# A change to a kernel

A Trainium2 kernel in raw Bass. Each change is traced through the code before it is run; then its result is given, and at the end why.

## The inputs

From the reference program:

~~~python
kernel_name = 'mk_vit_tower_postln_d4_tok_img256_r4_822c09'
~~~

The reference program's inputs, by name, type and shape:

~~~text
x: float32 [16, 3, 96, 96]
L0_tok_W: float32 [64, 768]
L0_tok_b: float32 [64]
L0_attn_ln_w: float32 [64]
L0_attn_ln_b: float32 [64]
L0_attn_Wu: float32 [64, 128]
L0_attn_bu: float32 [128]
L0_attn_Wv: float32 [64, 128]
L0_attn_bv: float32 [128]
L0_attn_Wbase: float32 [64, 128]
L0_attn_bbase: float32 [128]
L0_attn_q_w: float32 [1, 128]
L0_attn_q_b: float32 [1, 128]
L0_attn_k_w: float32 [1, 128]
L0_attn_k_b: float32 [1, 128]
L0_attn_w_rel: float32 [2047]
L0_attn_Wo: float32 [128, 64]
L0_attn_bo: float32 [64]
L0_ffn_gate_w: float32 [64, 8]
L0_ffn_gate_b: float32 [8]
L0_ffn_w1: float32 [8, 64, 256]
L0_ffn_b1: float32 [8, 256]
L0_ffn_w2: float32 [8, 256, 64]
L0_ffn_b2: float32 [8, 64]
L1_attn_nu_log: float32 [64]
L1_attn_theta_log: float32 [64]
L1_attn_gamma_log: float32 [64]
L1_attn_B_re: float32 [64, 64]
L1_attn_B_im: float32 [64, 64]
L1_attn_C_re: float32 [64, 64]
L1_attn_C_im: float32 [64, 64]
L1_ffn_router_w: float32 [8, 64]
L1_ffn_w1: float32 [8, 64, 64]
L1_ffn_b1: float32 [8, 64]
L1_ffn_w2: float32 [8, 64, 64]
L1_ffn_b2: float32 [8, 64]
L2_attn_Wq: float32 [64, 64]
L2_attn_Wk: float32 [64, 64]
L2_attn_Wv: float32 [64, 64]
L2_attn_Wo: float32 [64, 64]
L2_ffn_gamma: float32 [64]
L2_ffn_beta: float32 [64]
L2_ffn_Wr: float32 [64, 8]
L2_ffn_br: float32 [8]
L2_ffn_W1: float32 [8, 64, 128]
L2_ffn_b1: float32 [8, 128]
L2_ffn_W2: float32 [8, 128, 64]
L2_ffn_b2: float32 [8, 64]
L3_attn_W: float32 [64, 64]
L3_ffn_W1: float32 [64, 256]
L3_ffn_b1: float32 [256]
L3_ffn_Wg: float32 [256, 8]
L3_ffn_bg: float32 [8]
L3_ffn_Wd: float32 [8, 256, 64]
L3_ffn_bd: float32 [8, 64]
~~~

## The kernel

This version passes the check below. Parts that the changes do not touch are left out, as marked.

~~~python
from contextlib import ExitStack
import numpy as np
import concourse.bass as bass
from concourse import mybir
ALU = mybir.AluOpType
ACT = mybir.ActivationFunctionType
AX = mybir.AxisListType.X
F32 = mybir.dt.float32
BF16 = mybir.dt.bfloat16
I32 = mybir.dt.int32
P = 128
IMAGES, SIDE, PATCH, CHANNELS = 16, 96, 16, 3
POS = (SIDE // PATCH) ** 2
TOK = IMAGES * POS
D = 64
HALF = TOK // 2
TT, NT = 96, HALF // 96
PER = IMAGES // 2
IN_K = CHANNELS * PATCH * PATCH // P
E = 8
CAP = -(-5 * TOK // (4 * E))
MPE = 1024
HEADS, DH, TOP = 4, 16, 8
SPAD = 40
QT = 5
FT = 5
NEG = -1.0e30
EPS = 1e-5
FMAX = 3.4028234e38
PI = float(np.pi)
WIDTHS = [
# ... lines 32 to 45 left out
OFF = {}
# ... lines 47 to 50 left out
WCOLS = _at
GROUPS = {"tok": ("tok_w", "gamma_log"), "a0": ("bu", "bo_row"), "f0": ("gate_w", "w1_0"), "f0b": ("w2_0", "w2_0"),
          "cen": ("lru_c1", "b2_2"), "r1": ("lru_b1", "w1_1"), "r2": ("wq2", "w1_2"), "r3": ("W3", "Wd")}
CONST_WIDTHS = [("ident", P), ("ident2", P), ("centre", P), ("mean", 2), ("rope_c", POS), ("rope_s", POS), ("sign", 1),
                ("first", E)]
COFF = {}
_at = 0
for _name, _w in CONST_WIDTHS:
    COFF[_name] = (_at, _at + _w)
    _at += _w
CCOLS = _at
BCONST_WIDTHS = [("ones_tri", 2 * TT), ("ident", P), ("id2", D), ("selk", QT * P)]
BOFF = {}
_at = 0
for _name, _w in BCONST_WIDTHS:
    BOFF[_name] = (_at, _at + _w)
    _at += _w
BCOLS = _at
SEL1, SEL2 = 2 * E * P, E * P
SEMS = """tok_w const bconst sels maskk patch0 patch1 patch2 patch3 patch4 patch5
w_a0 w_f0 w_f0b w_cen w_r1 w_r2 w_r3
rows_c wo_c cen_c rows_zero still topped replaced filled idrep
acc sq xc var ve rs bc hp xn
dve_step act_step pool_step
lru_exp lru_ang lru_sin lru_tab
proj_base proj_base_sw proj_v proj_u silu_base silu_v silu_u rope_in q_ready k_ready qk_done kern_ready ctx_done uc_ready
logits exp_in exp_out onehot counted comb_split comb_turned comb_t ctf_ready gates z_done act_out gated y_done
guard_read guarded
lru_u lru_w
k_done q_done v2_done q_hi q_parts k_parts k_bounce k_bcast v2_ready score_mm score_red exp2_in exp2_out
prob2 prob2_t prob2_copied ctx2_done ctx2_ready
x3_done x3_ready s3_done h3_t h3_copied exp3_in exp3_out p3_ready p3_t p3_copied
h3_ready y3_done comb3_done g3_turned g3_ready hres
ln_stat ln_aggr stored""".split()
def tower(nc, patches, weights, consts, bconsts, sels, maskk, scratch, out):
    with ExitStack() as ctx:
        def sb(name, shape, dt=F32):
            return ctx.enter_context(nc.sbuf_tensor(name, shape, dt))
        S = {n: ctx.enter_context(nc.semaphore(n)) for n in SEMS}
        X = sb("patch_sb", [P, IN_K, TOK])
        WT = sb("weights_sb", [P, WCOLS])
        CT = sb("consts_sb", [P, CCOLS])
        BT = sb("bconsts_sb", [P, BCOLS], BF16)
        SL = sb("selectors", [P, SEL1 + SEL2], BF16)
        def w(name, rows=P, r0=0):
            a, b = OFF[name]
            return WT[r0:r0 + rows, a:b]
        def c(name, rows=P, r0=0):
            a, b = COFF[name]
            return CT[r0:r0 + rows, a:b]
        def cb(name, rows=P, r0=0):
            a, b = BOFF[name]
            return BT[r0:r0 + rows, a:b]
        HP = sb("h", [P, HALF])
        XN = sb("xn", [P, HALF])
        XC = sb("centred", [P, HALF])
        SQ = sb("squares", [P, HALF])
        VE = sb("var_eps", [TT, 4 * NT])
        RS = sb("rstd", [TT, 4 * NT])
# ... lines 110 to 113 left out
        V = sb("v_sb", [P, 8, P])
        QP, QS, KP, KS = (sb(n, [P, TOK]) for n in ("qp", "qs", "kp", "ks"))
        QF, KF = sb("q_rot", [P, TOK]), sb("k_rot", [P, TOK])
        ST, KT = sb("s_biased", [P, 8, POS]), sb("kernel_T", [P, 8, POS])
        UC = sb("u_ctx", [P, TOK])
# ... lines 119 to 126 left out
        CTF = sb("combine_parts_T32", [P, HALF])
        idle_in = sb("idle_operand", [P, 512], BF16)
        RING, GRING = 8, 4
        HR = sb("hidden", [P, RING, 2, HALF])
        HG = sb("hidden_gated", [P, GRING, 2, HALF])
        RY = sb("guard_y", [P, HALF])
# ... lines 133 to 138 left out
        Cin, Sin, Cout, Sout = (sb(n, [P, POS]) for n in ("rot_in_c", "rot_in_s", "rot_out_c", "rot_out_s"))
        rr = sb("decay", [P, TOK])
        ua, ub = sb("lru_ua", [P, TOK]), sb("lru_ub", [P, TOK])
        wst = sb("lru_state", [P, TOK])
        WC, WS = sb("lru_wc", [P, TOK]), sb("lru_ws", [P, TOK])
        QA = sb("q_parts12", [P, QT * P], BF16)
        QB = sb("q_part3_sel", [P, QT * P], BF16)
        q2b = sb("q2_tmp", [D, QT * P], BF16)
        qres = sb("q_rest", [P, QT * P])
        KB = sb("k_parts_img", [P, POS * D], BF16)
        k1f = sb("k_rest", [TT, NT * P])
        kp3 = sb("k_parts_tok", [TT, 3, NT * P], BF16)
        SC = sb("scores", [P, QT, HEADS, SPAD])
        REP = sb("scores_rest", [P, QT, HEADS, SPAD])
        PR = sb("probs", [P, QT, HEADS, 64])
        top = sb("top8", [P, QT, HEADS, 8])
        d20 = [sb(f"row_stat{i}", [P, QT * HEADS]) for i in range(2)]
        PT = sb("probs_T", [P, 2, QT * P])
        VB = sb("v_blockdiag", [P, 2, IMAGES, 2 * DH])
        CX = sb("ctx2_sb", [P, HALF])
        XT = sb("x3_T", [P, HALF])
        E3 = sb("exp3_sb", [P, 8, POS])
        S3 = sb("s3_sb", [P, 8, POS])
        r3 = [sb(f"row3_{i}", [P, 8]) for i in range(3)]
        ET = sb("probs3_T", [POS, 8, P])
        HB = sb("h_by_image", [POS, PER, P])
        HH = HR[:, 0:2, :, :].rearrange("p c h n -> p c (h n)")
        G3 = sb("gates3_T", [E, FT, P])
        YM = X[:, :, :].rearrange("p k t -> p (k t)")[:, 0:FT * E * D].rearrange("p (i e d) -> p i e d", e=E, d=D)
        YR = sb("y3_sum", [P, FT, D])
        R = sb("residual", [P, FT, D])
        stat = sb("ln_stat_sb", [P, FT, 6])
        mv = sb("ln_mean_var", [P, FT, 2])
        O = sb("out_sb", [P, FT, D])
        warm = sb("table_warm", [1, 1])
        PS = ctx.enter_context(nc.psum_tensor("ps", [P, 8, 512], F32))
        ZA, ZB, G, YB, MB = 0, 2, 4, 6, 7
        def two(bank, rows=P, r0=0):
            return PS[r0:r0 + rows, bank:bank + 2, 0:HALF]
        def flat2(bank, n, rows=P):
            return PS[0:rows, bank:bank + 2, :].rearrange("p b f -> p (b f)")[:, 0:n]
        def halves(ap):
            return ap.rearrange("p (h n) -> p h n", h=2)
        psY = PS[:, YB, 0:HALF]
        psVar = PS[0:TT, G, 0:2 * NT]
        psBC = PS[:, G + 1, 0:HALF]
        psBC2 = PS[:, G, 0:HALF]
        psL = PS[0:TT, MB, 0:2 * NT * E].rearrange("p (i e) -> p i e", e=E)
        psN = PS[0:TT, MB, 64:64 + 2 * NT * E].rearrange("p (i e) -> p i e", e=E)
        psCT = PS[0:6 * E, MB, 128:128 + HALF // 2].bitcast(BF16)
        def cols(t):
            return slice(t * TT, (t + 1) * TT)
        def rows(h):
            return slice(h * 64, h * 64 + 64)
        def img(b):
            return (b % 2) * 64, b // 2
        FFN = {0: (2 * E, lambda ch: ch // 2), 1: (E // 2, lambda ch: ch), 2: (E, lambda ch: ch)}
        BASE = {0: 0, 1: 2 * E, 2: 2 * E + E // 2}
        GBASE = {0: 0, 1: E, 2: E + E // 2}
        CHUNKS = 2 * E + E // 2 + E
        block = ctx.enter_context(nc.Block())
        @block.sync
        def _(sp):
            def load(group, sem):
                a, b = OFF[GROUPS[group][0]][0], OFF[GROUPS[group][1]][1]
                sp.dma_start(WT[:, a:b], weights[:, a:b]).then_inc(S[sem], 16)
            load("tok", "tok_w")
            for k in range(IN_K):
                sp.dma_start(X[:, k, :], patches[k]).then_inc(S[f"patch{k}"], 16)
            sp.dma_start(CT[:, :], consts).then_inc(S["const"], 16)
            load("a0", "w_a0")
            load("f0", "w_f0")
            sp.dma_start(BT[:, :], bconsts).then_inc(S["bconst"], 16)
            sp.wait_ge(S["rows_zero"], 3)
            sp.dma_start(SL[0:6 * E, :], sels).then_inc(S["sels"], 16)
            load("f0b", "w_f0b")
# ... lines 215 to 227 left out
            for i in range(4):
                at = (i // 2) * HALF + (i % 2) * P
                sp.dma_start(out[at:at + P, :], O[:, i, :]).then_inc(S["stored"], 16)
            for h in range(2):
                sp.dma_start(out[h * HALF + 2 * P:(h + 1) * HALF, :], O[32 * h:32 * h + 32, 4, :]).then_inc(S["stored"], 16)
            sp.wait_ge(S["stored"], 6 * 16)
        @block.gpsimd
        def _(pool):
            steps = [0]
            def link(ins):
                steps[0] += 1
                ins.then_inc(S["pool_step"], 1)
                pool.wait_ge(S["pool_step"], steps[0])
            def rstd(k):
                pool.wait_ge(S["ve"], k + 1)
                n = 4 * NT if k == 5 else 2 * NT
                pool.tensor_tensor(RS[:, 0:n], VE[:, 0:n], mhalf[0:TT, 0:n], ALU.pow).then_inc(S["rs"], 1)
            def gates32(n):
                pool.wait_ge(S["comb_t"], n + 1)
                pool.tensor_copy(CTF[0:6 * E, :], CT3[0:6 * E, :]).then_inc(S["ctf_ready"], 1)
# ... lines 248 to 251 left out
            for n, (t, value) in enumerate(fills):
                pool.memset(t, value).then_inc(S["filled"], 1)
            pool.wait_ge(S["filled"], len(fills))
            pool.wait_ge(S["lru_exp"], 2)
            link(pool.tensor_scalar(par[:, 4:5], par[:, 2:3], 1.0 / (2 * PI), None, ALU.mult))
# ... lines 257 to 268 left out
            pool.tensor_copy(KB[0:64, :].rearrange("p (s e) -> p s e", s=POS),
                             cb("id2", 64).unsqueeze(1).to_broadcast([64, POS, D])).then_inc(S["idrep"], 1)
            pool.wait_ge(S["idrep"], 1)
            pool.tensor_copy(QB[64:120, :], cb("selk", 56, 64)).then_inc(S["idrep"], 1)
            pool.wait_ge(S["idrep"], 2)
            rstd(1)
            gates32(0)
# ... lines 276 to 278 left out
            link(pool.tensor_scalar(tt1[:, 0:1], par[:, 6:7], par[:, 6:7], -2.0, ALU.mult, ALU.mult))
            link(pool.tensor_scalar(ck[:, 1:2], tt1[:, 0:1], 1.0, None, ALU.add))
            known = 1
            while known < POS - 1:
                n = min(known, POS - 1 - known)
                cz, sz = ck[:, known:known + 1], sk[:, known:known + 1]
                cj, sj = ck[:, 1:n + 1], sk[:, 1:n + 1]
                new = slice(known + 1, known + n + 1)
                link(pool.tensor_scalar(tt1[:, 0:n], sj, sz, None, ALU.mult))
                link(pool.tensor_scalar(tt2[:, 0:n], sj, cz, None, ALU.mult))
                link(pool.tensor_scalar(ck[:, new], cj, cz, None, ALU.mult))
                link(pool.tensor_scalar(sk[:, new], cj, sz, None, ALU.mult))
                link(pool.tensor_tensor(ck[:, new], ck[:, new], tt1[:, 0:n], ALU.subtract))
                link(pool.tensor_tensor(sk[:, new], sk[:, new], tt2[:, 0:n], ALU.add))
                known += n
            pool.tensor_scalar(Cin[:, :], ck[:, :], par[:, 3:4], None, ALU.mult).then_inc(S["lru_tab"], 1)
            pool.tensor_scalar(Sin[:, :], sk[:, :], par[:, 3:4], c("sign"), ALU.mult, ALU.mult).then_inc(S["lru_tab"], 1)
            pool.tensor_scalar(Cout[:, :], ck[:, :], c("sign"), None, ALU.mult).then_inc(S["lru_tab"], 1)
            pool.tensor_scalar(Sout[:, :], sk[:, :], -1.0, None, ALU.mult).then_inc(S["lru_tab"], 1)
            rstd(2)
            rstd(3)
            gates32(1)
            rstd(4)
            rstd(5)
            gates32(2)
            rstd(6)
            rstd(7)
            pool.wait_ge(S["ve"], 9)
            pool.tensor_tensor(m6[5][:, 0:FT], m6[4][:, 0:FT], mhalf[:, 0:FT], ALU.pow).then_inc(S["rs"], 1)
        @block.tensor
        def _(pe):
            mm = pe.matmul
            def idle(n, bank):
                for _ in range(n):
                    mm(PS[:, bank, :], idle_in[:, 0:P], idle_in[:, :], start=True, stop=True)
            def variance(k):
                idle(1, ZA)
                pe.wait_ge(S["sq"], k + 1)
                for t in range(NT):
                    last = mm(psVar[:, 2 * t:2 * t + 2], SQ[:, cols(t)], c("mean"), start=True, stop=True)
                last.then_inc(S["var"], 1)
            def broadcast(dst, at):
                for t in range(NT):
                    for h in range(2):
                        last = mm(dst[rows(h), cols(t)], RS[:, at + 2 * t + h:at + 2 * t + h + 1].to_broadcast([TT, D]),
                                  c("ident", TT)[:, 0:TT], start=True, stop=True)
                last.then_inc(S["bc"], 1)
            def spread(k):
                idle(4, ZA)
                pe.wait_ge(S["rs"], k + 1)
                broadcast(psBC, 0)
                idle(2, ZA)
            def residual(name, stop=False):
                mm(psY, c(name), HP[:, :], start=True, stop=stop, skip_group_check=True)
            def logits(n, src, weight):
                for t in range(NT):
                    last = mm(PS[0:TT, MB, 2 * E * t:2 * E * (t + 1)], src[:, cols(t)], w(weight), start=True, stop=True)
                last.then_inc(S["logits"], 1)
            def ffn(n, src):
# ... lines 338 to 341 left out
                def up(ch):
                    z = ZA if ch % 2 == 0 else ZB
                    if ch >= 2:
                        pe.wait_ge(S["act_out"], BASE[n] + ch - 1)
                    for h in range(2):
                        last = mm(PS[:, z + h, 0:HALF], w1[rows(h), ch, :], src[rows(h), :], start=True, stop=True)
                    last.then_inc(S["z_done"], 1)
                def gate(g, before):
                    for h in range(2):
                        if before > 0:
                            pe.wait_ge(S["gated"], 2 * (BASE[n] + before - 1) + h + 1)
                        mm(PS[:, G + h, 0:HALF], sel[:, g, h, :], CT3[:, :], start=True, stop=True)\
                            .then_inc(S["gates"], 1)
                def down(ch):
                    pe.wait_ge(S["gated"], 2 * (BASE[n] + ch) + 2)
                    for h in range(2):
                        last = mm(PS[rows(h), YB, 0:HALF], w2[:, ch, :], HG[:, ch % GRING, h, :],
                                  start=False, stop=(ch == chunks - 1), skip_group_check=True)
                    last.then_inc(S["y_done"], 1)
# ... lines 361 to 395 left out
                down(chunks - 1)
            pe.wait_ge(S["still"], 1)
            pe.wait_ge(S["rows_c"], 2)
            pe.wait_ge(S["filled"], 1)
            mm(psY, w("tok_b_row", 1), ones[0:1, :], start=True, stop=False, skip_group_check=True)
            tokw = w("tok_w").rearrange("p (k d) -> p k d", k=IN_K)
# ... lines 402 to 447 left out
            pe.wait_ge(S["silu_u"], 1)
            pe.wait_ge(S["wo_c"], 1)
            pe.wait_ge(S["hp"], 1)
            residual("ident")
# ... lines 452 to 473 left out
            for bank, name in ((ZA, "lru_b1"), (ZB, "lru_b2")):
                for h in range(2):
                    last = mm(PS[:, bank + h, 0:HALF], w(name)[rows(h), :], HP[rows(h), :], start=True, stop=True)
                last.then_inc(S["lru_u"], 1)
            pe.wait_ge(S["cen_c"], 1)
            residual("ident")
            idle(9, MB)
# ... lines 481 to 496 left out
            for t in range(NT):
                last = mm(PS[0:TT, ZA, t * P:(t + 1) * P], HP[:, cols(t)], w("wk"), start=True, stop=True)
            last.then_inc(S["k_done"], 1)
            for h in range(2):
                last = mm(PS[:, ZB + h, 0:HALF], w("wq2")[rows(h), :],
                          HP[rows(h), :].rearrange("p (b n) -> p n b", n=POS), start=True, stop=True)
            last.then_inc(S["q_done"], 1)
            for b8 in range(PER):
                for hp in range(2):
                    for h in range(2):
                        last = mm(PS[hp * 64:hp * 64 + POS, G + h, b8 * 32:(b8 + 1) * 32],
                                  HP[rows(h), b8 * POS:(b8 + 1) * POS],
                                  w("wv2")[rows(h), hp * 32:(hp + 1) * 32], start=True, stop=True)
            last.then_inc(S["v2_done"], 1)
            residual("ident")
            idle(8, MB)
            pe.wait_ge(S["q_parts"], 3)
            idle(4, MB)
            pe.wait_ge(S["idrep"], 2)
            pe.wait_ge(S["maskk"], 16)
            pe.wait_ge(S["k_bcast"], 16)
            n = 0
            for j in range(QT):
                for g in range(j + 1):
                    keys = min(8, POS - 8 * g)
                    if n >= 4:
                        pe.wait_ge(S["score_red"], n - 3)
                    k2 = 120 if g == j else 112
                    mm(PS[:, n % 4, 0:keys * D].rearrange("p (s e) -> p s e", e=D), QA[:, j * P:(j + 1) * P],
                       cb("id2").unsqueeze(1).to_broadcast([P, keys, D]), start=True, stop=False)
                    mm(PS[:, n % 4, 0:keys * D], QB[0:k2, j * P:(j + 1) * P],
                       KB[0:k2, g * 8 * D:(g * 8 + keys) * D], start=False, stop=True).then_inc(S["score_mm"], 1)
                    n += 1
            pe.wait_ge(S["score_red"], n)
            idle(7, MB)
            pe.wait_ge(S["topped"], QT * HEADS)
            idle(7, MB)
            pe.wait_ge(S["replaced"], QT * HEADS)
            idle(7, MB)
            pe.wait_ge(S["exp2_in"], 1)
            idle(4, MB)
            pe.wait_ge(S["exp2_out"], 1)
            idle(7, MB)
            pe.wait_ge(S["prob2"], 1)
            for pair in range(2):
                z = flat2(ZA if pair == 0 else ZB, QT * P)
                for j in range(QT):
                    last = pe.transpose(z[:, j * P:(j + 1) * P],
                                        PR[:, j, 2 * pair:2 * pair + 2, :].rearrange("p h s -> p (h s)"), c("ident"))
                last.then_inc(S["prob2_t"], 1)
            pe.wait_ge(S["prob2_copied"], 2)
            pe.wait_ge(S["v2_ready"], 4)
            for b8 in range(PER):
                for pair in range(2):
                    for h in range(2):
                        src = PT[:, pair, :].rearrange("p (j h n b) -> p h b j n", j=QT, h=2, b=8)
                        last = mm(PS[h * 64 + pair * 32:h * 64 + pair * 32 + 32, MB, b8 * SPAD:(b8 + 1) * SPAD]
                                  .rearrange("p (j n) -> p j n", j=QT),
                                  VB[:, pair, h * PER + b8, :], src[:, h, b8], start=True, stop=True)
            last.then_inc(S["ctx2_done"], 1)
            idle(2, ZA)
            pe.wait_ge(S["ctx2_ready"], 1)
            mm(psY, w("wo2"), CX[:, :], start=False, stop=True, skip_group_check=True).then_inc(S["acc"], 1)
            variance(5)
            pe.wait_ge(S["rs"], 6)
            broadcast(psBC2, 2 * NT)
            spread(5)
            pe.wait_ge(S["xn"], 2)
# ... lines 565 to 570 left out
            pe.wait_ge(S["hp"], 7)
            mm(PS[:, ZB, 0:HALF], w("W3"), HP[:, :], start=True, stop=True).then_inc(S["x3_done"], 1)
            for b8 in range(PER):
                last = pe.transpose(PS[0:POS, G + b8 // 4, (b8 % 4) * P:(b8 % 4 + 1) * P],
                                    HP[:, b8 * POS:(b8 + 1) * POS], c("ident"))
            last.then_inc(S["h3_t"], 1)
            residual("ident")
# ... lines 578 to 609 left out
            def tok3(i, ch):
                return HH[:, ch, i * P:min(TOK, (i + 1) * P)]
            def n3(i):
                return P if i < 4 else 64
# ... lines 614 to 644 left out
        def _(act):
            steps = [0]
            def link(ins):
                steps[0] += 1
                ins.then_inc(S["act_step"], 1)
                act.wait_ge(S["act_step"], steps[0])
            def square(k, sem, count):
                act.wait_ge(S[sem], count)
                act.activation(SQ[:, :], psY, ACT.Square).then_inc(S["sq"], 1)
            def table(func):
                act.activation(warm[:, :], warm[:, :], func)
            def hidden(n, func, chunk):
                for ch in chunk:
                    at = BASE[n] + ch
                    act.wait_ge(S["z_done"], at + 1)
                    if at >= RING:
                        act.wait_ge(S["gated"], 2 * (at - RING) + 2)
                    act.activation(HR[:, at % RING, :, :], two(ZA if ch % 2 == 0 else ZB), func,
                                   bias=w(f"b1_{n}")[:, ch:ch + 1]).then_inc(S["act_out"], 1)
            act.wait_ge(S["tok_w"], 16)
            link(act.activation(par[:, 0:1], w("nu"), ACT.Exp))
            link(act.activation(par[:, 1:2], par[:, 0:1], ACT.Exp, scale=-1.0))
            act.activation(par[:, 2:3], w("theta"), ACT.Exp).then_inc(S["lru_exp"], 1)
            act.activation(par[:, 3:4], w("gamma_log"), ACT.Exp).then_inc(S["lru_exp"], 1)
            act.wait_ge(S["lru_ang"], 1)
            act.activation(par[:, 5:6], par[:, 4:5], ACT.Sin).then_inc(S["lru_sin"], 1)
            act.activation(par[:, 6:7], par[:, 4:5], ACT.Sin, scale=0.5).then_inc(S["lru_sin"], 1)
            act.wait_ge(S["filled"], 6)
            table(ACT.Silu)
            square(0, "acc", 1)
            act.wait_ge(S["w_a0"], 16)
            act.wait_ge(S["proj_base"], 1)
            act.activation(halves(B1[:, :]), two(ZA), ACT.Silu, bias=w("bbase")).then_inc(S["silu_base"], 1)
            act.wait_ge(S["proj_base_sw"], 1)
            act.activation(halves(B2[:, :]), two(G), ACT.Silu, bias=w("bbase_sw")).then_inc(S["silu_base"], 1)
# ... lines 680 to 683 left out
            act.wait_ge(S["proj_v"], 1)
            act.activation(V[:, :, :].rearrange("p q e -> p (q e)"), flat2(ZB, 8 * P), ACT.Silu)\
               .then_inc(S["silu_v"], 1)
            act.wait_ge(S["proj_u"], 1)
            act.activation(halves(U[:, :]), two(YB), ACT.Silu, bias=w("bu")).then_inc(S["silu_u"], 1)
            table(ACT.Exp)
            square(1, "acc", 2)
            act.wait_ge(S["exp_in"], 1)
            act.activation(ex[0:TT, :, :], t8[0][0:TT, :, :], ACT.Exp).then_inc(S["exp_out"], 1)
            act.wait_ge(S["w_f0"], 16)
            hidden(0, ACT.Relu, range(2 * E))
            table(ACT.Gelu)
            square(2, "acc", 3)
            square(3, "acc", 4)
            act.wait_ge(S["w_r1"], 16)
            hidden(1, ACT.Gelu, range(1))
            act.wait_ge(S["exp_in"], 2)
            act.activation(m6[2][0:TT, :], m6[1][0:TT, :], ACT.Tanh, scale=0.5).then_inc(S["exp_out"], 1)
            hidden(1, ACT.Gelu, range(1, E // 2))
            table(ACT.Exp)
            square(4, "y_done", BASE[2])
            act.wait_ge(S["v2_done"], 1)
            for hp in range(2):
                for h in range(2):
                    act.activation(VB[hp * 64:hp * 64 + POS, :, h * PER:(h + 1) * PER, hp * DH:(hp + 1) * DH],
                                   PS[hp * 64:hp * 64 + POS, G + h, 0:256].rearrange("p (b a d) -> p a b d", a=2, d=DH),
                                   ACT.Copy).then_inc(S["v2_ready"], 1)
            act.wait_ge(S["exp2_in"], 1)
            act.activation(SC[:, :, :, :], SC[:, :, :, :], ACT.Exp).then_inc(S["exp2_out"], 1)
            table(ACT.Gelu)
            act.wait_ge(S["prob2_t"], 2)
            act.activation(PT[:, 1, :], flat2(ZB, QT * P), ACT.Copy).then_inc(S["prob2_copied"], 1)
            act.wait_ge(S["ctx2_done"], 1)
            act.activation(CX[:, :].rearrange("p (b n) -> p b n", n=POS),
                           PS[:, MB, 0:PER * SPAD].rearrange("p (b n) -> p b n", n=SPAD)[:, :, 0:POS],
                           ACT.Copy).then_inc(S["ctx2_ready"], 1)
            square(5, "acc", 5)
            act.wait_ge(S["w_r2"], 16)
            hidden(2, ACT.Gelu, range(1))
            act.wait_ge(S["exp_in"], 3)
            act.activation(m6[2][0:TT, :], m6[1][0:TT, :], ACT.Tanh, scale=0.5).then_inc(S["exp_out"], 1)
            hidden(2, ACT.Gelu, range(1, E))
            table(ACT.Exp)
            square(6, "y_done", CHUNKS)
            act.wait_ge(S["x3_done"], 1)
            act.activation(XT[:, :], PS[:, ZB, 0:HALF], ACT.Copy).then_inc(S["x3_ready"], 1)
            act.wait_ge(S["h3_t"], 1)
            act.activation(HB[:, :, :].rearrange("p b d -> p (b d)"), flat2(G, PER * P, POS), ACT.Copy)\
               .then_inc(S["h3_copied"], 1)
            act.wait_ge(S["exp3_in"], 1)
            act.activation(E3[:, :, :], S3[:, :, :], ACT.Exp, scale=float(D) ** -0.5).then_inc(S["exp3_out"], 1)
            table(ACT.Gelu)
            act.wait_ge(S["p3_t"], 1)
            act.activation(ET[:, :, :].rearrange("p q t -> p (q t)"), flat2(ZB, 8 * P, POS), ACT.Copy)\
               .then_inc(S["p3_copied"], 1)
            square(7, "acc", 6)
# ... lines 740 to 746 left out
            act.wait_ge(S["exp_in"], 4)
            act.activation(ex[:, 0:FT, :], t8[0][:, 0:FT, :], ACT.Exp).then_inc(S["exp_out"], 1)
            act.wait_ge(S["g3_turned"], 1)
            act.activation(G3[:, 0:4, :].rearrange("p i t -> p (i t)"), PS[0:E, MB, 0:512], ACT.Copy)\
               .then_inc(S["g3_ready"], 1)
            act.wait_ge(S["g3_turned"], 2)
            act.activation(G3[:, 4, 0:64], PS[0:E, MB, 0:64], ACT.Copy).then_inc(S["g3_ready"], 1)
        @block.vector
        def _(dve):
            steps = [0]
            def step(ins):
                steps[0] += 1
                ins.then_inc(S["dve_step"], 1)
            def sync():
                dve.wait_ge(S["dve_step"], steps[0])
            def link(ins):
                step(ins)
                sync()
            def centre_rows(a, parts, groups, sem):
                x = WT[0:parts, a:a + groups * D].rearrange("p (g d) -> p g d", d=D)
                link(dve.tensor_reduce(csum[0:parts, 0:groups], x, AX, ALU.add))
                sums = csum[0:parts, 0:groups].unsqueeze(2).to_broadcast([parts, groups, D])
                dve.scalar_tensor_tensor(x, sums, -1.0 / D, x, ALU.mult, ALU.add).then_inc(S[sem], 1)
            def variance(k):
                dve.wait_ge(S["sq"], k + 1)
                dve.tensor_copy(XC[:, :], psY).then_inc(S["xc"], 1)
                dve.wait_ge(S["var"], k + 1)
                if k == 5:
                    step(dve.tensor_scalar(VE[:, 2 * NT:4 * NT], psVar, 1.0 + EPS, EPS * EPS, ALU.mult, ALU.add))
                    sync()
                dve.tensor_scalar(VE[:, 0:2 * NT], psVar, EPS, None, ALU.add).then_inc(S["ve"], 1)
            def normalise(k, dst, sem):
                dve.wait_ge(S["bc"], k + 1 if k < 5 else k + 2)
                dve.tensor_tensor(dst, XC[:, :], psBC, ALU.mult).then_inc(S[sem], 1)
            def col(x, p, n):
                return x[0:p, 0:n].unsqueeze(2).to_broadcast([p, n, E])
            def t_(x, p, n):
                return x[0:p, 0:n, :]
            def top_first(dst, score, best, tmp, mxi, p, n):
                link(dve.tensor_tensor(t_(tmp, p, n), t_(score, p, n), col(best, p, n), ALU.is_equal))
                link(dve.tensor_tensor(t_(tmp, p, n), t_(tmp, p, n),
                                       c("first", p).unsqueeze(1).to_broadcast([p, n, E]), ALU.mult))
                link(dve.tensor_reduce(mxi[0:p, 0:n], t_(tmp, p, n), AX, ALU.max))
                link(dve.tensor_tensor(t_(dst, p, n), t_(tmp, p, n), col(mxi, p, n), ALU.is_equal))
            def split_gates(n):
                link(dve.tensor_copy(comb3[:, :, 0:E], comb[0:TT, :, :]))
                link(dve.tensor_tensor(t8[1][0:TT, :, :], comb[0:TT, :, :], comb3[:, :, 0:E], ALU.subtract))
                link(dve.tensor_copy(comb3[:, :, E:2 * E], t8[1][0:TT, :, :]))
                dve.tensor_tensor(comb3[:, :, 2 * E:3 * E], t8[1][0:TT, :, :], comb3[:, :, E:2 * E],
                                  ALU.subtract).then_inc(S["comb_split"], 1)
                dve.wait_ge(S["comb_turned"], n + 1)
                dve.tensor_copy(CT3[0:6 * E, :], psCT).then_inc(S["comb_t"], 1)
            def top2(n):
# ... lines 800 to 803 left out
                link(dve.tensor_reduce(m6[4][0:p, :], lg[0:p, :, :], AX, ALU.max))
                dve.tensor_tensor(m6[1][0:p, :], m6[4][0:p, :], m6[0][0:p, :], ALU.subtract).then_inc(S["exp_in"], 1)
                top_first(t8[3], lg, m6[4], t8[1], m6[3], p, k)
                dve.wait_ge(S["exp_out"], n + 1)
# ... lines 808 to 813 left out
            def gate_hidden(n):
                chunks, gate_of = FFN[n]
                for ch in range(chunks):
                    at = BASE[n] + ch
                    dve.wait_ge(S["act_out"], at + 1)
                    if at >= GRING:
                        dve.wait_ge(S["y_done"], at - GRING + 1)
                    for h in range(2):
                        dve.wait_ge(S["gates"], 2 * (GBASE[n] + gate_of(ch)) + h + 1)
                        dve.tensor_tensor(HG[:, at % GRING, h, :], HR[:, at % RING, h, :], PS[:, G + h, 0:HALF], ALU.mult)\
                           .then_inc(S["gated"], 1)
            dve.memset(idle_in[:, :], 0.0).then_inc(S["still"], 1)
            dve.memset(SL[:, :], 0.0).then_inc(S["rows_zero"], 1)
            dve.memset(CT3[:, :], 0.0).then_inc(S["rows_zero"], 1)
            dve.memset(CTF[:, :], 0.0).then_inc(S["rows_zero"], 1)
            dve.wait_ge(S["tok_w"], 16)
            centre_rows(OFF["tok_w"][0], P, IN_K, "rows_c")
            dve.wait_ge(S["rows_c"], 1)
            centre_rows(OFF["tok_b_row"][0], 1, 2, "rows_c")
            variance(0)
# ... lines 834 to 836 left out
            dve.wait_ge(S["hp"], 1)
            dve.tensor_scalar(XN[:, :], QF[:, 0:HALF], w("ln_w"), w("ln_b"), ALU.mult, ALU.add).then_inc(S["xn"], 1)
            dve.wait_ge(S["w_a0"], 16)
            centre_rows(OFF["Wo"][0], P, 1, "dve_step")
# ... lines 841 to 845 left out
            def imgs(x):
                return x[:, :].rearrange("p (b n) -> p b n", b=IMAGES)
            def parity(x):
                return x[:, :].rearrange("p (q a n) -> p a q n", a=2, n=POS)
# ... lines 850 to 852 left out
            link(dve.tensor_tensor(imgs(QS), imgs(QS), tab_s, ALU.mult))
            dve.tensor_tensor(QF[:, :], QP[:, :], QS[:, :], ALU.add).then_inc(S["q_ready"], 1)
            dve.wait_ge(S["rope_in"], 3)
            step(dve.tensor_tensor(imgs(KP), imgs(KP), tab_c, ALU.mult))
            dve.wait_ge(S["rope_in"], 4)
            link(dve.tensor_tensor(imgs(KS), imgs(KS), tab_s, ALU.mult))
            dve.tensor_tensor(KF[:, :], KP[:, :], KS[:, :], ALU.add).then_inc(S["k_ready"], 1)
            dve.wait_ge(S["qk_done"], 1)
            s8 = PS[:, ZA, 0:8 * POS].rearrange("p (q m) -> p q m", q=8)
# ... lines 862 to 871 left out
            def router(n, scaled):
                p, k = TT, 2 * NT
                dve.wait_ge(S["logits"], n + 1)
                if scaled is not None:
                    dve.wait_ge(S["rs"], scaled + 1)
                    link(dve.tensor_tensor(lg[0:p, :, :], psL, col(RS, p, k), ALU.mult))
                if n == 0:
                    link(dve.tensor_tensor(lg[0:p, :, :], lg[0:p, :, :],
                                           w("gb0", p).unsqueeze(1).to_broadcast([p, k, E]), ALU.add))
                if n == 2:
                    link(dve.tensor_tensor(lg[0:p, :, :], psL,
                                           w("br", p).unsqueeze(1).to_broadcast([p, k, E]), ALU.add))
# ... lines 884 to 912 left out
            def by_image(ap):
                return ap[:, :].rearrange("p (h b n) -> p h b n", h=2, b=8)
            def over_images(tab):
                return tab[:, :].unsqueeze(1).unsqueeze(1).to_broadcast([P, 2, 8, POS])
# ... lines 917 to 931 left out
            dve.wait_ge(S["k_done"], 1)
            psK = PS[0:TT, ZA, 0:NT * P].rearrange("p (t h e) -> p h t e", t=NT, h=2)
            def by_half(x):
                return x.rearrange("p (h t e) -> p h t e", h=2, t=NT)
            dve.tensor_copy(by_half(kp3[:, 0, :]), psK).then_inc(S["k_parts"], 1)
            dve.wait_ge(S["k_parts"], 1)
            link(dve.tensor_tensor(by_half(k1f[:, :]), psK, by_half(kp3[:, 0, :]), ALU.subtract))
            dve.tensor_copy(kp3[:, 1, :], k1f[:, :]).then_inc(S["k_parts"], 1)
            dve.wait_ge(S["k_parts"], 2)
            dve.tensor_tensor(kp3[:, 2, :], k1f[:, :], kp3[:, 1, :], ALU.subtract).then_inc(S["k_parts"], 1)
            def slots(x, r0=0, n=P):
                return x[r0:r0 + n, :].rearrange("p (j h r) -> p h j r", j=QT, h=2)
            dve.wait_ge(S["q_done"], 1)
            psQ = PS[:, ZB:ZB + 2, 0:320].rearrange("p h (j r) -> p h j r", j=QT)
            dve.tensor_copy(slots(QA), psQ).then_inc(S["q_hi"], 1)
            dve.wait_ge(S["q_hi"], 1)
            link(dve.tensor_tensor(slots(qres), psQ, slots(QA), ALU.subtract))
            dve.tensor_copy(QA[64:128, :], qres[64:128, :]).then_inc(S["q_parts"], 1)
            dve.wait_ge(S["q_parts"], 1)
            dve.tensor_copy(q2b[:, :], qres[0:64, :]).then_inc(S["q_parts"], 1)
            dve.wait_ge(S["q_parts"], 2)
            dve.tensor_tensor(QB[0:64, :], qres[0:64, :], q2b[:, :], ALU.subtract).then_inc(S["q_parts"], 1)
            n = 0
            for j in range(QT):
                for g in range(j + 1):
                    keys = min(8, POS - 8 * g)
                    dve.wait_ge(S["score_mm"], n + 1)
                    dve.tensor_reduce(SC[:, j, :, 8 * g:8 * g + keys].rearrange("p h s -> p s h"),
                                      PS[:, n % 4, 0:keys * D].rearrange("p (s h d) -> p s h d", h=HEADS, d=DH),
                                      AX, ALU.max).then_inc(S["score_red"], 1)
                    n += 1
            dve.wait_ge(S["score_red"], n)
            for j in range(QT):
                for h in range(HEADS):
                    dve.max(top[:, j, h, :], SC[:, j, h, :]).then_inc(S["topped"], 1)
            dve.wait_ge(S["topped"], QT * HEADS)
            for j in range(QT):
                for h in range(HEADS):
                    dve.match_replace(REP[:, j, h, :], top[:, j, h, :], SC[:, j, h, :], 3 * NEG)\
                        .then_inc(S["replaced"], 1)
            dve.wait_ge(S["replaced"], QT * HEADS)
            sc20 = SC[:, :, :, :].rearrange("p j h s -> p (j h) s")
            rep20 = REP[:, :, :, :].rearrange("p j h s -> p (j h) s")
            pr20 = PR[:, :, :, 0:SPAD].rearrange("p j h s -> p (j h) s")
            def row20(x):
                return x.unsqueeze(2).to_broadcast([P, QT * HEADS, SPAD])
            link(dve.tensor_tensor(rep20, sc20, rep20, ALU.not_equal))
            dve.tensor_tensor(sc20, sc20, row20(top[:, :, :, 0].rearrange("p j h -> p (j h)")), ALU.subtract)\
               .then_inc(S["exp2_in"], 1)
            dve.wait_ge(S["exp2_out"], 1)
            link(dve.tensor_tensor(pr20, sc20, rep20, ALU.mult))
            link(dve.tensor_reduce(d20[0][:, :], pr20, AX, ALU.add))
            link(dve.reciprocal(d20[1][:, :], d20[0][:, :]))
            dve.tensor_tensor(pr20, pr20, row20(d20[1][:, :]), ALU.mult).then_inc(S["prob2"], 1)
            dve.wait_ge(S["prob2_t"], 1)
            dve.tensor_copy(PT[:, 0, :], flat2(ZA, QT * P)).then_inc(S["prob2_copied"], 1)
            variance(5)
            dve.wait_ge(S["bc"], 6)
            link(dve.tensor_tensor(XN[:, :], XC[:, :], psBC2, ALU.mult))
            dve.tensor_scalar(XN[:, :], XN[:, :], w("gam2"), w("bet2"), ALU.mult, ALU.add).then_inc(S["xn"], 1)
            normalise(5, HP[:, :], "hp")
            router(2, None)
            top2(2)
            gate_hidden(2)
            variance(6)
            normalise(6, HP[:, :], "hp")
            dve.wait_ge(S["s3_done"], 1)
            s3 = PS[:, ZA:ZA + 2, 0:4 * POS].rearrange("p h (q m) -> p h q m", q=4)
            def row3(x):
                return x[:, :].rearrange("p (h q) -> p h q", h=2).unsqueeze(3).to_broadcast([P, 2, 4, POS])
            def by3(x):
                return x[:, :, :].rearrange("p (h q) m -> p h q m", h=2)
            link(dve.tensor_reduce(r3[0][:, :].rearrange("p (h q) -> p h q", h=2), s3, AX, ALU.max))
            dve.tensor_tensor(by3(S3), s3, row3(r3[0]), ALU.subtract).then_inc(S["exp3_in"], 1)
            dve.wait_ge(S["exp3_out"], 1)
            link(dve.tensor_reduce(r3[1][:, :], E3[:, :, :], AX, ALU.add))
            link(dve.reciprocal(r3[2][:, :], r3[1][:, :]))
            dve.tensor_tensor(by3(E3), by3(E3), row3(r3[2]), ALU.mult).then_inc(S["p3_ready"], 1)
            variance(7)
# ... lines 1011 to 1014 left out
            link(dve.tensor_reduce(m6[0][:, 0:FT], lg[:, 0:FT, :], AX, ALU.max))
            dve.tensor_tensor(t8[0][:, 0:FT, :], lg[:, 0:FT, :], col(m6[0], P, FT), ALU.subtract).then_inc(S["exp_in"], 1)
            top_first(t8[2], lg, m6[0], t8[1], m6[1], P, FT)
            dve.wait_ge(S["exp_out"], 4)
# ... lines 1019 to 1038 left out
            dve.wait_ge(S["ln_aggr"], FT)
            dve.tensor_scalar(m6[4][:, 0:FT], mv[:, :, 1], EPS, None, ALU.add).then_inc(S["ve"], 1)
            dve.wait_ge(S["rs"], 9)
            for i in range(FT):
                p = P if i < 4 else 64
                dve.tensor_scalar(O[0:p, i, :], R[0:p, i, :], mv[0:p, i, 0:1], m6[5][0:p, i:i + 1],
                                  ALU.subtract, ALU.mult).then_inc(S["hp"], 1)
def _constants():
    cst = np.zeros((P, CCOLS), np.float32)
    bcs = np.zeros((P, BCOLS), np.float32)
    def put(dst, off, name, a, r0=0):
        s, e = off[name]
        dst[r0:r0 + a.shape[0], s:e] = a.reshape(a.shape[0], -1)
# ... lines 1052 to 1062 left out
    put(cst, COFF, "first", np.tile(E - np.arange(E), (P, 1)))
# ... lines 1064 to 1069 left out
    put(bcs, BOFF, "selk", np.tile((np.arange(IMAGES)[:, None] == image) & real, (3, 1)).astype(np.float32), 64)
# ... lines 1071 to 1082 left out
def _pack(i):
    pk = np.zeros((P, WCOLS), np.float32)
    def put(name, a, r0=0):
        s, e = OFF[name]
        pk[r0:r0 + a.shape[0], s:e] = a.reshape(a.shape[0], -1)
    def col(name, a):
        put(name, a.reshape(-1, 1))
    def both(name, a):
        put(name, a)
        put(name, a, 64)
    def diag(name, a):
        r, n = a.shape
        s, e = OFF[name]
        pk[0:r, s:s + n] = a
        pk[r:2 * r, s + n:e] = a
    def over(name, a):
        put(name, np.tile(a.reshape(1, -1), (P, 1)))
    def swap(a):
        return np.concatenate([a[..., 64:], a[..., :64]], -1)
    put("tok_w", i["L0_tok_W"].T.reshape(IN_K, P, D).transpose(1, 0, 2))
    put("tok_b_row", np.tile(i["L0_tok_b"], 2).reshape(1, -1))
# ... lines 1104 to 1119 left out
    at = np.arange(POS)
    both("bias_rel", i["L0_attn_w_rel"][MPE - 1 + at[:, None] - at[None, :]])
    put("Wo", i["L0_attn_Wo"])
    put("bo_row", np.tile(i["L0_attn_bo"], 2).reshape(1, -1))
    def parts(name, b2):
        diag(name, np.tile(b2, (3, 1)))
# ... lines 1126 to 1162 left out
def kernel(**inputs):
# ... lines 1164 to 1178 left out
    args = [nc.dram_tensor(n, a.shape, mybir.dt.from_np(a.dtype), kind="ExternalInput").ap()
            for n, a in arrays.items()]
    scratch = nc.dram_tensor("k_scratch", (3, TOK, D), BF16, kind="Internal").ap()
    out = nc.dram_tensor("out_0", (TOK, D), F32, kind="ExternalOutput").ap()
# ... lines 1183 to 1186 left out
~~~

## The check

Each version is built for the chip and then run in the instruction-level simulator with its race detector on. The run must end, and the outputs must be finite and agree with the reference within bounds. A version can fail by a data race, a semaphore race, a deadlock, NaN or inf, wrong values, a read of memory that it has not written, or a refusal by the build. The simulator fills memory that was never written with NaN and refuses most reads of bytes that still belong to an earlier tile.

## Change 1, to the kernel above

~~~diff
--- before.py
+++ after.py
@@ -69,7 +69,7 @@
 SEL1, SEL2 = 2 * E * P, E * P
 SEMS = """tok_w const bconst sels maskk patch0 patch1 patch2 patch3 patch4 patch5
 w_a0 w_f0 w_f0b w_cen w_r1 w_r2 w_r3
-rows_c wo_c cen_c rows_zero still topped replaced filled idrep
+rows_c wo_c cen_c rows_zero still topped replaced masked filled idrep
 acc sq xc var ve rs bc hp xn
 dve_step act_step pool_step
 lru_exp lru_ang lru_sin lru_tab
@@ -151,6 +151,7 @@
         SC = sb("scores", [P, QT, HEADS, SPAD])
         REP = sb("scores_rest", [P, QT, HEADS, SPAD])
         PR = sb("probs", [P, QT, HEADS, 64])
+        EX2 = sb("exp2_sb", [P, QT, HEADS, SPAD])
         top = sb("top8", [P, QT, HEADS, 8])
         d20 = [sb(f"row_stat{i}", [P, QT * HEADS]) for i in range(2)]
         PT = sb("probs_T", [P, 2, QT * P])
@@ -193,6 +194,12 @@
         def img(b):
             return (b % 2) * 64, b // 2
         FFN = {0: (2 * E, lambda ch: ch // 2), 1: (E // 2, lambda ch: ch), 2: (E, lambda ch: ch)}
+        def probs_turned(t):
+            at = (G + t % 2, 256 * (t // 2)) if t < 4 else (ZA, 0)
+            return PS[:, at[0], at[1]:at[1] + 2 * P].rearrange("p (a q) -> p a q", a=2)
+        TILES = [4, 3, 2, 1, 0]
+        def score_groups(t):
+            return [(sum(j + 1 for j in TILES[:t]) + g, g, min(8, POS - 8 * g)) for g in range(TILES[t] + 1)]
         BASE = {0: 0, 1: 2 * E, 2: 2 * E + E // 2}
         GBASE = {0: 0, 1: E, 2: E + E // 2}
         CHUNKS = 2 * E + E // 2 + E
@@ -299,6 +306,19 @@
             rstd(3)
             gates32(1)
             rstd(4)
+            for t in range(QT):
+                j = TILES[t]
+                pool.wait_ge(S["topped"], HEADS * (t + 1))
+                pool.tensor_tensor(EX2[:, j, :, :], SC[:, j, :, :],
+                                   top[:, j, :, 0].unsqueeze(2).to_broadcast([P, HEADS, SPAD]), ALU.subtract)\
+                    .then_inc(S["exp2_in"], 1)
+                if t < QT - 1:
+                    pool.wait_ge(S["replaced"], HEADS * (t + 1))
+                    pool.tensor_tensor(REP[:, j, :, :], REP[:, j, :, :],
+                                       top[:, j, :, 0].unsqueeze(2).to_broadcast([P, HEADS, SPAD]), ALU.subtract)\
+                        .then_inc(S["exp2_in"], 1)
+                    pool.wait_ge(S["exp2_out"], 2 * t + 2)
+                    pool.tensor_tensor(EX2[:, j, :, :], EX2[:, j, :, :], REP[:, j, :, :], ALU.subtract).then_inc(S["masked"], 1)
             rstd(5)
             gates32(2)
             rstd(6)
@@ -515,10 +535,9 @@
             pe.wait_ge(S["idrep"], 2)
             pe.wait_ge(S["maskk"], 16)
             pe.wait_ge(S["k_bcast"], 16)
-            n = 0
-            for j in range(QT):
-                for g in range(j + 1):
-                    keys = min(8, POS - 8 * g)
+            def scores(t):
+                j = TILES[t]
+                for n, g, keys in score_groups(t):
                     if n >= 4:
                         pe.wait_ge(S["score_red"], n - 3)
                     k2 = 120 if g == j else 112
@@ -526,26 +545,24 @@
                        cb("id2").unsqueeze(1).to_broadcast([P, keys, D]), start=True, stop=False)
                     mm(PS[:, n % 4, 0:keys * D], QB[0:k2, j * P:(j + 1) * P],
                        KB[0:k2, g * 8 * D:(g * 8 + keys) * D], start=False, stop=True).then_inc(S["score_mm"], 1)
-                    n += 1
-            pe.wait_ge(S["score_red"], n)
-            idle(7, MB)
-            pe.wait_ge(S["topped"], QT * HEADS)
-            idle(7, MB)
-            pe.wait_ge(S["replaced"], QT * HEADS)
-            idle(7, MB)
-            pe.wait_ge(S["exp2_in"], 1)
-            idle(4, MB)
-            pe.wait_ge(S["exp2_out"], 1)
-            idle(7, MB)
-            pe.wait_ge(S["prob2"], 1)
-            for pair in range(2):
-                z = flat2(ZA if pair == 0 else ZB, QT * P)
-                for j in range(QT):
-                    last = pe.transpose(z[:, j * P:(j + 1) * P],
-                                        PR[:, j, 2 * pair:2 * pair + 2, :].rearrange("p h s -> p (h s)"), c("ident"))
+            def turn(t):
+                pe.wait_ge(S["prob2"], t + 1)
+                if t >= 2:
+                    pe.wait_ge(S["prob2_copied"], t - 1)
+                for pair in range(2):
+                    last = pe.transpose(probs_turned(t)[:, pair, :],
+                                        PR[:, TILES[t], 2 * pair:2 * pair + 2, :].rearrange("p h s -> p (h s)"), c("ident"))
                 last.then_inc(S["prob2_t"], 1)
-            pe.wait_ge(S["prob2_copied"], 2)
             pe.wait_ge(S["v2_ready"], 4)
+            for t in range(QT):
+                scores(t)
+                if t >= 2:
+                    turn(t - 2)
+            turn(QT - 2)
+            idle(5, MB)
+            turn(QT - 1)
+            idle(2, MB)
+            pe.wait_ge(S["prob2_copied"], QT)
             for b8 in range(PER):
                 for pair in range(2):
                     for h in range(2):
@@ -708,11 +725,18 @@
                     act.activation(VB[hp * 64:hp * 64 + POS, :, h * PER:(h + 1) * PER, hp * DH:(hp + 1) * DH],
                                    PS[hp * 64:hp * 64 + POS, G + h, 0:256].rearrange("p (b a d) -> p a b d", a=2, d=DH),
                                    ACT.Copy).then_inc(S["v2_ready"], 1)
-            act.wait_ge(S["exp2_in"], 1)
-            act.activation(SC[:, :, :, :], SC[:, :, :, :], ACT.Exp).then_inc(S["exp2_out"], 1)
+            def probs_copy(t):
+                act.wait_ge(S["prob2_t"], t + 1)
+                act.activation(PT[:, :, TILES[t] * P:(TILES[t] + 1) * P], probs_turned(t), ACT.Copy)\
+                   .then_inc(S["prob2_copied"], 1)
+            for t in range(QT):
+                for n, x in enumerate((EX2, REP) if t < QT - 1 else (EX2,)):
+                    act.wait_ge(S["exp2_in"], 2 * t + n + 1)
+                    act.activation(x[:, TILES[t], :, :], x[:, TILES[t], :, :], ACT.Exp).then_inc(S["exp2_out"], 1)
+                if t >= 1:
+                    probs_copy(t - 1)
             table(ACT.Gelu)
-            act.wait_ge(S["prob2_t"], 2)
-            act.activation(PT[:, 1, :], flat2(ZB, QT * P), ACT.Copy).then_inc(S["prob2_copied"], 1)
+            probs_copy(QT - 1)
             act.wait_ge(S["ctx2_done"], 1)
             act.activation(CX[:, :].rearrange("p (b n) -> p b n", n=POS),
                            PS[:, MB, 0:PER * SPAD].rearrange("p (b n) -> p b n", n=SPAD)[:, :, 0:POS],
@@ -951,40 +975,36 @@
             dve.tensor_copy(q2b[:, :], qres[0:64, :]).then_inc(S["q_parts"], 1)
             dve.wait_ge(S["q_parts"], 2)
             dve.tensor_tensor(QB[0:64, :], qres[0:64, :], q2b[:, :], ALU.subtract).then_inc(S["q_parts"], 1)
-            n = 0
-            for j in range(QT):
-                for g in range(j + 1):
-                    keys = min(8, POS - 8 * g)
+            def over_keys(x):
+                return x.unsqueeze(2).to_broadcast([P, HEADS, SPAD])
+            def normalised(t):
+                j = TILES[t]
+                dve.wait_ge(S["masked"], t + 1)
+                link(dve.tensor_reduce(d20[0][:, j * HEADS:(j + 1) * HEADS], EX2[:, j, :, :], AX, ALU.add))
+                link(dve.reciprocal(d20[1][:, j * HEADS:(j + 1) * HEADS], d20[0][:, j * HEADS:(j + 1) * HEADS]))
+                dve.tensor_tensor(PR[:, j, :, 0:SPAD], EX2[:, j, :, :], over_keys(d20[1][:, j * HEADS:(j + 1) * HEADS]),
+                                  ALU.mult).then_inc(S["prob2"], 1)
+            for t in range(QT):
+                j = TILES[t]
+                for n, g, keys in score_groups(t):
                     dve.wait_ge(S["score_mm"], n + 1)
                     dve.tensor_reduce(SC[:, j, :, 8 * g:8 * g + keys].rearrange("p h s -> p s h"),
                                       PS[:, n % 4, 0:keys * D].rearrange("p (s h d) -> p s h d", h=HEADS, d=DH),
                                       AX, ALU.max).then_inc(S["score_red"], 1)
-                    n += 1
-            dve.wait_ge(S["score_red"], n)
-            for j in range(QT):
+                dve.wait_ge(S["score_red"], n + 1)
                 for h in range(HEADS):
                     dve.max(top[:, j, h, :], SC[:, j, h, :]).then_inc(S["topped"], 1)
-            dve.wait_ge(S["topped"], QT * HEADS)
-            for j in range(QT):
+                dve.wait_ge(S["topped"], HEADS * (t + 1))
                 for h in range(HEADS):
                     dve.match_replace(REP[:, j, h, :], top[:, j, h, :], SC[:, j, h, :], 3 * NEG)\
                         .then_inc(S["replaced"], 1)
-            dve.wait_ge(S["replaced"], QT * HEADS)
-            sc20 = SC[:, :, :, :].rearrange("p j h s -> p (j h) s")
-            rep20 = REP[:, :, :, :].rearrange("p j h s -> p (j h) s")
-            pr20 = PR[:, :, :, 0:SPAD].rearrange("p j h s -> p (j h) s")
-            def row20(x):
-                return x.unsqueeze(2).to_broadcast([P, QT * HEADS, SPAD])
-            link(dve.tensor_tensor(rep20, sc20, rep20, ALU.not_equal))
-            dve.tensor_tensor(sc20, sc20, row20(top[:, :, :, 0].rearrange("p j h -> p (j h)")), ALU.subtract)\
-               .then_inc(S["exp2_in"], 1)
-            dve.wait_ge(S["exp2_out"], 1)
-            link(dve.tensor_tensor(pr20, sc20, rep20, ALU.mult))
-            link(dve.tensor_reduce(d20[0][:, :], pr20, AX, ALU.add))
-            link(dve.reciprocal(d20[1][:, :], d20[0][:, :]))
-            dve.tensor_tensor(pr20, pr20, row20(d20[1][:, :]), ALU.mult).then_inc(S["prob2"], 1)
-            dve.wait_ge(S["prob2_t"], 1)
-            dve.tensor_copy(PT[:, 0, :], flat2(ZA, QT * P)).then_inc(S["prob2_copied"], 1)
+                if t > 0:
+                    normalised(t - 1)
+            dve.wait_ge(S["replaced"], HEADS * QT)
+            link(dve.tensor_tensor(REP[:, j, :, :], SC[:, j, :, :], REP[:, j, :, :], ALU.not_equal))
+            dve.wait_ge(S["exp2_out"], 2 * QT - 1)
+            dve.tensor_tensor(EX2[:, j, :, :], EX2[:, j, :, :], REP[:, j, :, :], ALU.mult).then_inc(S["masked"], 1)
+            normalised(QT - 1)
             variance(5)
             dve.wait_ge(S["bc"], 6)
             link(dve.tensor_tensor(XN[:, :], XC[:, :], psBC2, ALU.mult))
~~~

### Trace

1. Hunks in order.
- SEMS gains `masked`.
- A new buffer `EX2` [P, 5, 4, 40] F32, 3200 bytes a partition.
- Helpers `probs_turned`, `TILES = [4, 3, 2, 1, 0]`, `score_groups`.
- Pool: a five-trip loop between `rstd(4)` and `rstd(5)`, touching `EX2`, `SC`, `REP`, `top`, and `topped`, `replaced`, `exp2_in`, `exp2_out`, `masked`.
- PE: `scores(t)` and `turn(t)` are interleaved, `v2_ready` is waited for earlier, and transposes move to banks 4, 5 and 0.
- ACT: nine Exp activations and five copies `probs_copy`.
- DVE: per-tile reduce, max, replace and `normalised`; its copy of `PT[:, 0, :]` goes.

2. Group numbering. `score_groups(0)` gives n = 0..4 with j = 4, keys 8, 8, 8, 8, 4. t = 1 starts at 5 (j = 3, n = 5..8), t = 2 at 9 (9..11), t = 3 at 12 (12, 13), t = 4 at 14. PE and DVE use the same list, so `score_mm` n+1 and `score_red` n-3 pair as they should. After the DVE inner loop n is the tile's last index, so `dve.wait_ge(S["score_red"], n + 1)` is 5, 9, 12, 14, 15. The `max` therefore reads finished columns. Columns of `SC` that no reduce writes (j = 0 has only keys 0..7) rely on fills in left-out lines; the old `max` read all 40 columns too, and those columns keep their name and place.

3. Does the Pool loop read `SC`, `top` and `REP` in time? It waits `topped` ≥ 4(t+1), incremented by the `max` instructions, which themselves follow the `score_red` wait. For `REP` it waits `replaced` ≥ 4(t+1). All slices are per j, so the DVE work on the next tile is on other bytes. All operands are fp32 in SBUF, and a GpSimd tensor_tensor there is legal; the broadcast `top[:, j, :, 0].unsqueeze(2)` has shape [P, 4, 40].

4. Counts of `exp2_in`. Pool raises it twice for t = 0..3 and once for t = 4, total 9. ACT waits 2t+n+1: 1, 2 for t = 0; 5, 6 for t = 2; 9 for t = 4. `exp2_out` likewise ends at 9. Pool waits 2t+2 = 2, 4, 6, 8 before `EX2 - REP`, so both exponentials have finished. DVE waits `2 * QT - 1` = 9 before its product. Each side has one incrementing engine, so no foreign increment can meet a wait.

5. `masked` has two incrementers: could DVE's fifth be confused with one of Pool's four? DVE raises it after the trip t = 4, and that trip ends with `normalised(3)`, which waits `masked` ≥ 4. Pool's four are complete by then, and Pool makes none at t = 4 because of `if t < QT - 1`. The fifth increment is ordered, and `normalised(4)` waits for 5.

6. Are the values still right? Old: exp(s - max) times the flag that s differs from the replaced row. New for t < 4: a top-eight entry has `REP` = -3e30, minus the maximum still about -3e30, Exp gives 0, and exp(s - max) - 0 stays. Any other entry has `REP` = s; both buffers take the same Pool subtraction and the same ACT Exp, so the difference is exactly 0. What of a row with fewer than eight allowed keys? Replaced masked entries give 0 - 0. What if a row's maximum were itself -1e30? Then -3e30 + 1e30 = -2e30, Exp 0, and the eight top entries give 1, as before; the sum is not zero. Nothing overflows, since 3e30 is far below FMAX. For t = 4, `not_equal` and the product repeat the old arithmetic, with `SC` now left unmodified by ACT. That `not_equal` follows `wait_ge(S["replaced"], HEADS * QT)` and is linked before the product.

7. Same-engine hazards on DVE. In `normalised`, the reduce and the reciprocal are `link`ed, so each is waited for before its reader. `match_replace` follows the wait on `topped`. `d20` is sliced [P, 4] per j, and `over_keys` makes [P, 4, 40]. Nothing is left to program order alone, which the Trainium skill's VectorE page warns does not make a read after a write safe.

8. PSUM banks. Scores occupy banks n % 4 = 0..3. `turn(0)` writes bank 4 columns 0..255, `turn(1)` bank 5, `turn(2)` bank 4 columns 256..511, `turn(3)` bank 5, `turn(4)` bank 0. Can `turn(2)` write bank 4 while ACT reads it? The skill's PSUM page says any same bank and quadrant collide, whatever the columns. PE waits `prob2_copied` ≥ t-1: 1 for t = 2, 2 for t = 3, so the copy from the same bank is over. While ACT copies bank 4 for t = 0, PE writes bank 5 or score banks only.

9. Bank 4 and 5 earlier content is V2, read by ACT into `VB`. PE's `pe.wait_ge(S["v2_ready"], 4)` precedes all scores, and ACT gets there needing only `v2_done` and older events. Bank 0 at `turn(4)`: its last score group was n = 12, reduced before `prob2` reached 5. The following `idle(1, ZA)` and `psVar` in bank 4 come after `prob2_copied` ≥ 5. `idle(…, MB)` touches bank 7, and its ctx2 matmuls come later on PE.

10. Deadlock, by hand. PE runs scores 0, 1, 2, turn 0, scores 3, turn 1, scores 4, turn 2, turn 3, turn 4. `turn(0)` needs `prob2` 1, from DVE trip t = 1, whose reduces need `score_mm` 9, issued before. That `normalised(0)` needs `masked` 1, from Pool after ACT's two exps of t = 0; ACT has no copy to wait for at t = 0. ACT at t = 1 does both exps, then waits `prob2_t` 1: available. Of ACT, Pool t = 1 needs only `exp2_out` 4, before that copy.

11. Middle and last. DVE t = 2 needs `score_mm` 12, already issued before `turn(0)`. DVE t = 3 needs 14, issued after `turn(0)`, which needs only `prob2` 1. DVE t = 4 needs n = 14, issued after `turn(1)`, which needs `prob2` 2 from trip 2. `turn(2)` needs `prob2` 3 (trip 3) and one copy; `turn(3)` needs `prob2` 4 (trip 4) and two; `turn(4)` needs `prob2` 5 and three copies. ACT's exp at t = 4 waits `exp2_in` 9, which Pool raises after `topped` 20, and its copy of t = 2 asks `prob2_t` 3. Every arrow points back.

12. Shapes and remaining names. `probs_copy` writes `PT[:, :, j*P:(j+1)*P]`, [P, 2, P], from a [P, 2, P] view of one bank; that is the old layout pair by j, which the ctx2 view reads. The transpose takes [P, 128] of `PR`; columns 40..63 rest on the left-out fills, as before. The removed waits on `prob2_t` in DVE went with the copy they guarded; `variance(5)` waits `sq` 6, downstream of everything. Pool's `rstd(5)` waits `ve` 6, also downstream, so the new loop in front delays nothing that it needs. The SBUF total cannot be formed, since `WCOLS` is left out; the growth is 3200 bytes.

13. Weighing. No printed line yields a race or a cycle. The riskiest new access is `turn(2)` into the bank that ACT is copying, closed by `pe.wait_ge(S["prob2_copied"], t - 1)`; next is the shared `masked`, closed by `normalised(t - 1)`. Only the unseen space total and fills remain open. The forecast is that the version passes.

Verdict before the run: it passes the check (chance of passing: 88 in 100).

### Result

The version passed the check. It also gave the right result on a Trainium2 chip.

## Why change 1 passed

A near version failed with a data race:

~~~text
PsumBankConflict: PSUM bank conflict (core 0): PE WRITE(ps) and the earlier Activation READ(ps) both use PSUM bank 4, partitions 0-31, and nothing orders them: the earlier instruction is Activation instruction #54 and engine PE is only synchronized with Activation instructions through #53.
Prior Instruction I-1265 : ACT Activation wait:S[prob2_t]>=1 out=[dt.float32@probs_T_set+512:[[1280, 128], [640, 2], [1, 128]]] in=[dt.float32@ps_set+2048:[[4096, 128], [1, 256]], 0, 1, 0] func=ActivationFunctionType.Copy  update:S[prob2_copied]++1
[cut]
~~~

From that version to this one:

~~~diff
--- before.py
+++ after.py
@@ -196,6 +196,6 @@
         FFN = {0: (2 * E, lambda ch: ch // 2), 1: (E // 2, lambda ch: ch), 2: (E, lambda ch: ch)}
         def probs_turned(t):
-            at = (G, 256 * t) if t < 4 else (ZA, 0)
-            return flat2(at[0], 1024)[:, at[1]:at[1] + 2 * P].rearrange("p (a q) -> p a q", a=2)
+            at = (G + t % 2, 256 * (t // 2)) if t < 4 else (ZA, 0)
+            return PS[:, at[0], at[1]:at[1] + 2 * P].rearrange("p (a q) -> p a q", a=2)
         TILES = [4, 3, 2, 1, 0]
         def score_groups(t):
@@ -548,4 +548,6 @@
             def turn(t):
                 pe.wait_ge(S["prob2"], t + 1)
+                if t >= 2:
+                    pe.wait_ge(S["prob2_copied"], t - 1)
                 for pair in range(2):
                     last = pe.transpose(probs_turned(t)[:, pair, :],
~~~

The place most easily broken is the reuse of PSUM bank 4 by the interleaved transposes. `probs_turned` puts tiles 0 and 2 in bank 4 (columns 0 and 256) and tiles 1 and 3 in bank 5, while ACT evacuates each tile with `probs_copy`. Different columns do not help: the PSUM page of the Trainium skill says that two engines on one bank and quadrant at once collide whatever the bytes.

Two lines keep it right. `G + t % 2` sends consecutive tiles to different banks, and `pe.wait_ge(S["prob2_copied"], t - 1)` makes `turn(2)` wait for the first copy (tile 0) and `turn(3)` for the second (tile 1), which are the copies out of the same banks.

The near version had `at = (G, 256 * t)` and no such wait, so tiles 0 and 1 shared bank 4. Its message names a PE write to bank 4 against an Activation read that waits `S[prob2_t]>=1`, writes `probs_T_set+512` and raises `prob2_copied`: the copy of tile 0. The unordered PE write is likely `turn(1)`, which waited only for `prob2` 2. Nothing in that count depends on ACT's copy of tile 0.

The trace in hindsight. The forecast was right. Step 8 decided it: it asked about the same bank at other columns and closed it with the `prob2_copied` wait, counts 1 and 2, which recount correctly.

Step 7 holds: the last `tensor_tensor` of `normalised` is not linked, but its inputs `d20[1]` and `EX2` are waited for through `link` and `masked`, and its output `PR` is read by PE only after the wait on `prob2`.

Steps 2 and 12 rested on left-out fills of `SC` and `PR`, and step 13 on an unseen space total; the pass settles these for the simulator, and the correct result on a Trainium2 chip supports them there.

To carry over. When transposes and their evacuation are interleaved tile by tile, list the PSUM bank of each tile and check that every write waits for the other engine's last read of that bank, even at other columns.
